# Cross-attention block with layer norms and per-expert GELU feed-forward layers

A Trainium2 kernel in raw Bass, and a series of changes to it. Each change is traced through the code, then its result is given.

Every engine runs `batches`, which calls `body` for b = -1 to B, so the projections of the next batch ("fills") run beside the scores and heads of the current one in STEPS = 12 steps. TensorE forms the projections, the scores and the expert products from HI and LO halves in PSUM; ACT copies the HI half out, DVE subtracts to get LO, Pool stores `q_stage`, `k_stage` and `x1T` to scratch in HBM, and SP gathers them back. Layer-norm statistics go from ACT's `square` into the scratch that `fold_in` names, through DVE's `fold` into `part`, out by Pool's `store_sums`, back by SP's `load_sums`, and through DVE's `moments` into rows that are stored and broadcast. Then `experts` runs the feed-forward layers in buffers of the attention phase; `hid`, for one, lies over `q_stage`. All order between engines and DMAs comes from counted semaphores.

## The inputs

The reference program's inputs, by name, type and shape:

~~~text
x: float32 [16, 224, 512]
ctx_1024: float32 [16, 750, 512]
g_xattn: float32 [1]
g_ffn: float32 [1]
L0_xattn_Wq: float32 [512, 512]
L0_xattn_Wk: float32 [512, 512]
L0_xattn_Wv: float32 [512, 512]
L0_xattn_Wo: float32 [512, 512]
L0_ffn_w1: float32 [8, 512, 2048]
L0_ffn_b1: float32 [8, 2048]
L0_ffn_w2: float32 [8, 2048, 512]
L0_ffn_b2: float32 [8, 512]
~~~

## The kernel

This version passes the check below. Parts that the changes do not touch are left out, as marked.

~~~python
from contextlib import ExitStack
import concourse.bass as bass
from concourse import mybir
F32 = mybir.dt.float32
F32R = mybir.dt.float32r
I32 = mybir.dt.int32
ALU = mybir.AluOpType
ACT = mybir.ActivationFunctionType
P = 128
HI, LO = 0, 1
TERMS = ((HI, HI), (HI, LO), (LO, HI))
RSQRT_SEED = float(0x5F3759DF)
EPS = 1e-5
def rsqrt_steps(nc, y, v, tmp, var):
    yield lambda: nc.vector.tensor_scalar(v, var, EPS, None, ALU.add)
    yield lambda: nc.vector.tensor_scalar(y.bitcast(I32), v.bitcast(I32), -0.5, RSQRT_SEED, ALU.mult, ALU.add)
    for _ in range(3):
        yield lambda: nc.vector.scalar_tensor_tensor(out=tmp, in0=y, scalar=-0.5, in1=y, op0=ALU.mult, op1=ALU.mult)
        yield lambda: nc.vector.tensor_tensor(tmp, tmp, v, ALU.mult)
        yield lambda: nc.vector.scalar_tensor_tensor(out=y, in0=tmp, scalar=1.5, in1=y, op0=ALU.add, op1=ALU.mult)
RSQRT_STEPS = 11
FOLD_STEPS = 6
MOMENT_STEPS = 3
def flamingo_block(nc, io, scr, out):
    B, L, D = io["x"].shape
    KT = D // P
    S = 3 * io["ctxT"].shape[3] // KT
    HEADS = 4
    HD = P // HEADS
    LT = L // 2
    SC = S // 3
    ST = S // 6
    STEPS = KT * 3
    SCALE = float(HD) ** -0.5
    E, C, _, _ = io["w1"].shape
    FC = 2 * P
    T = B * L // E
    NB = T // L
    COPIES = 3
    TB = 32
    LB = L // TB
    AHEAD = 6
    RING = 6
    VISIT = STEPS // 2
# ... lines 45 to 47 left out
    FILL = [(1, "K", 0), (1, "O", 0), (2, "K", 1), (2, "O", 1), (3, "K", 2), (3, "V", 2),
# ... lines 49 to 51 left out
    FILL_FIRST = [(0, "K", 6), (1, "T", 0), (1, "T", 1), (2, "Q", 0), (3, "Q", 1), (4, "K", 7), (5, "K", 8), (6, "K", 9),
# ... lines 53 to 55 left out
    FILL_LAST = [(0, "K", 0), (0, "K", 1), (1, "K", 2), (1, "O", 0), (2, "K", 3), (2, "V", 2), (3, "O", 1),
                 (3, "V", 3), (4, "V", 4), (5, "V", 5), (6, "K", 4), (7, "K", 5)]
    K_FIRST = {i: n + 1 for n, i in enumerate(i for _, k, i in FILL_FIRST if k == "K")}
    BANK = {(k, i): g % 3 for g, (_, k, i) in enumerate(FILL)}
    BANK_FIRST = {(k, i): g % 3 for g, (_, k, i) in enumerate(FILL_FIRST)}
    BANK_0 = {(k, i): g % 3 for g, (_, k, i) in enumerate(FILL_0)}
    BANK_BESIDE = {(k, i): g % 3 for g, (_, k, i) in enumerate(FILL_LAST)} | {("K", 4): 2, ("K", 5): 2}
    BANK_LAST = {("O", 0): 0, ("O", 1): 1}
    W_HI = {3: (4, 5), 5: (6, 7)}
    W_LO = {0: (2,), 1: (3,), 3: (4, 5), 5: (6, 7)}
    TURNS = {("T", 0): 24, ("Q", 0): 15}
    CTX_HI = {1: 2}
    CTX_LO = {1: 1, 2: 2}
    CTX_SPLITS = {5: 0, 6: 1, 7: 2}
    FOLD_AT = {-1: {7: (0,)}, 0: {6: (0,)}, B - 2: {3: (1,)}, B - 1: {4: (1,)}, B: {10: (1,)}}
    FOLD_USUAL = {3: (1,), 4: (0,)}
    HIDDEN_AT = {7: [(0, 0, 0)], 8: [(0, 0, 1)], 9: [(0, 1, 0)], 10: [(0, 1, 1)], 12: [(1, 0, 0), (1, 0, 1)]}
    def known(b, value):
        return isinstance(b, int) and b == value
# ... lines 75 to 84 left out
    def fills_at(b, s):
        return [(k, i) for t, k, i in fills(b) if t == s]
    def bank_of(b, kind, i):
        if known(b, 0):
            return BANK_0[kind, i]
        if known(b, B - 1):
            return BANK_BESIDE[kind, i]
        return (BANK_FIRST if known(b, -1) else BANK)[kind, i]
    def target(b, kind, i):
        return {"K": b + (i + AHEAD) // STEPS, "V": b + (i < 2), "Q": b + (i < KT), "T": b + 1}.get(kind, b - 1)
    def nth(kind, b, i):
        if kind == "K":
            return K_FIRST[i] if known(b, -1) else STEPS * b + AHEAD + i + 1
        return {"V": 6, "Q": KT, "T": 2, "O": 2}[kind] * target(b, kind, i) + tile_of(kind, i) + 1
    def tile_of(kind, i):
        return i % KT if kind == "Q" else i % 6 if kind == "V" else i
    def step_of(i):
        return (i + AHEAD) % STEPS
    def attends(b):
        return not isinstance(b, int) or 0 <= b < B
    def follows(b):
        return not isinstance(b, int) or b > 0
    def prepares(b, ahead=1):
        return not isinstance(b, int) or b + ahead < B
    def folds_at(b, s):
        return FOLD_AT.get(b, FOLD_USUAL).get(s, ())
    def whiches(b):
        return [w for s in range(STEPS) for w in folds_at(b, s)]
    def nth_fold(b, which):
        return sum(len(whiches(n)) for n in range(-1, b)) + whiches(b).index(which) + 1
    def own(eng):
        eng.nop(nofuse=True)
    def at(eng, sem_, value):
        if not isinstance(value, int) or value > 0:
            eng.wait_ge(sem_, value)
    def alone(eng, sem_, value):
        at(eng, sem_, value)
        own(eng)
    def batches(eng, body):
        body(-1, -1, 1)
        body(0, 0, 0)
        body(1, 0, 1)
        for h in range(1, (B - 2) // 2):
            body(2 * h, h, 0)
            body(2 * h + 1, h, 1)
        body(B - 2, (B - 2) // 2, 0)
        body(B - 1, (B - 2) // 2, 1)
        body(B, B // 2, 0)
    def experts(eng, body):
        body(0)
        body(1)
        with eng.Fori(2, E - 1) as e:
            body(e)
        body(E - 1)
    with ExitStack() as ctx:
        def sb(name, shape, dt=F32):
            return ctx.enter_context(nc.sbuf_tensor(name, shape, dt))
        def sem(name):
            return ctx.enter_context(nc.semaphore(name))
        scores_ps = ctx.enter_context(nc.psum_tensor("scores_ps", [P, HEADS, 512], F32))
        heads_ps = ctx.enter_context(nc.psum_tensor("heads_ps", [P, 512], F32))
        fill_ps = ctx.enter_context(nc.psum_tensor("fill_ps", [P, 3, 512], F32))
# ... lines 147 to 179 left out
        HALF = (KT // 2) * D
# ... lines 181 to 184 left out
        SLOT = HEADS * 2 * L
        assert T <= D and KT * FC == 2 * D == HALF and HALF <= 3 * 2 * SC and 2 * T == 4 * L
        def v_place(par, i):
            return 6 + i if i < 2 and par else i
        def halves_in(slot):
            return min(2 * len(w), -(-SLOT * (slot + 1) // HALF))
        def raw_of(e, m, c):
            if known(e, 0) and m == 1 and c < 2:
                return x_raw[:, 0:HALF] if c == 0 else ctx_raw[:].rearrange("p r s -> p (r s)")[:, 0:HALF]
            if m == 1:
                return v_flat[:, c % 2 * HALF:(c % 2 + 1) * HALF]
            return v_flat[:, 2 * HALF:3 * HALF] if c % 2 == 0 else probs_flat[:, 2 * SLOT:2 * SLOT + HALF]
        def w_tile(e, m, c):
            return raw_of(e, m, c).rearrange("p (t f) -> p t f", t=KT if m == 1 else 2)
        w1 = w["V"][:].rearrange("p a t d -> p (a t d)").rearrange("p (s a t f) -> p s a t f", s=2, a=2, t=KT)
        w2 = w["K"][:].rearrange("p a t d -> p (a t d)").rearrange("p (s a t d) -> p s a t d", s=2, a=2, t=2)
        xt = w["Q"][:].rearrange("p a t d -> p (a t d)")[:, 0:2 * KT * T].rearrange("p (a t l) -> p a t l", a=2, t=KT)
        xt_raw = [ctx_raw[:, r, 0:2 * T].rearrange("p (t l) -> p t l", t=2) for r in range(2)]
        hid = q_stage[:].rearrange("p r h l -> p (r h l)").rearrange("p (k l) -> p k l", k=2).bitcast(F32)
        hid_hl = ctx_hl[:].rearrange("p c a t s -> p (c a t s)")[:, 0:8 * T].rearrange("p (s a k l) -> p s a k l", s=2, a=2, k=2)
        norm = xnT[:].rearrange("p a t l -> p (a t l)")[:, 0:2 * T].rearrange("p (a l) -> p a l", a=2).bitcast(F32)
        q_flat = q_stage[:].rearrange("p r h l -> p (r h) l").bitcast(F32)
        def fold_in(b):
            return x_t if known(b, B) else q_flat
        outT = probs_flat[:, 0:KT * T].rearrange("p (t l) -> p t l", t=KT)
        resT = probs_flat[:, SLOT:SLOT + KT * T].rearrange("p (t l) -> p t l", t=KT)
        y_ps = scores_ps
        hid_ps = [fill_ps[:, 0, :], fill_ps[:, 1, :], fill_ps[:, 2, :], heads_ps[:]]
        def fill_bank(b, kind, i):
            return scores_ps[:, BANK_LAST[kind, i], :] if known(b, B) else fill_ps[:, bank_of(b, kind, i), :]
        def ctx_chunk(c, a):
            return ctx_hl[:, c, a].rearrange("p t s -> p (t s)")
        s_w_in = [sem(f"w_in{r}") for r in range(2 * len(w))]
# ... lines 218 to 224 left out
        s_bn, s_aggr, s_rsqrt = sem("bn_x"), sem("aggr_x"), sem("rsqrt_step")
        s_sq, s_fold, s_part_st, s_gath_in = sem("squares"), sem("fold_step"), sem("part_stored"), sem("gath_in")
        s_tot, s_mom, s_stat, s_clear = sem("totals"), sem("moment_step"), sem("stat_rows"), sem("cleared")
        s_xT_in, s_mr_in, s_x_cent, s_x_norm = sem("xT_in"), sem("x_mr_in"), sem("x_centred"), sem("x_normed")
# ... lines 229 to 250 left out
        def chunk_place(par, c):
            return (3 * par + c) % 2
        def chunk_round(h, par, c):
            return 3 * h + (3 * par + c) // 2
        @block.sync
        def _(sp):
            def load_ctx(n, h, par, c):
                alone(sp, s_ctx_lo, 3 * n + c - 1)
                place = chunk_place(par, c)
                sp.dma_start(ctx_raw[:, place], io["ctxT"][bass.ds(n, 1), c].rearrange("a p s -> p (a s)")
                             ).then_inc(s_ctx_in[place], 16)
            def gather_k(n, j):
                r = j % 3
                alone(sp, s_k_st[j % RING], 16 * (2 * n + j // RING + 1))
                alone(sp, s_scores, STEPS * n + j - 2)
                for t, half in enumerate((HI, LO, HI)):
                    sp.dma_start(k_st3[t * HD:(t + 1) * HD, r].bitcast(F32),
                                 scr["k"][j % RING, half].rearrange("(j p) s -> p j s", p=HD)).then_inc(s_k_in[r], 16)
            def gather_q(n, mt):
                r = mt % 2
                alone(sp, s_q_st[mt], 16 * (n + 1))
                alone(sp, s_scores, STEPS * n + 3 * (mt - 2) + 3)
                for t, half in enumerate((HI, HI, LO)):
                    sp.dma_start(q_st3[t * HD:(t + 1) * HD, r].bitcast(F32),
                                 scr["q"][mt, half].rearrange("(j p) l -> p j l", p=HD)).then_inc(s_q_in[r], 16)
            def load_w(n):
                sp.dma_start(w_raw[n], io[f"W{'KQVO'[n // 2]}T"][n % 2]).then_inc(s_w_in[n], 16)
            def body(b, h, par):
                nh, npar = (h, 1) if par == 0 else (h + 1, 0)
                for s in range(STEPS):
                    if s + 2 < STEPS and attends(b):
                        gather_k(b, s + 2)
                    if s + 2 >= STEPS and prepares(b):
                        gather_k(b + 1, s + 2 - STEPS)
                    if attends(b) and s in (0, 3, 6):
                        gather_q(b, s // 3 + 1)
                    if prepares(b) and s == 10:
                        gather_q(b + 1, 0)
                    if known(b, B - 1) and s == 0:
                        expert_start()
                    if known(b, B - 1) and s == 5:
                        load_w1(0, 1)
                    if attends(b) and prepares(b) and s in (1, 2, 6):
                        load_ctx(b + 1, nh, npar, {1: 0, 2: 1, 6: 2}[s])
                    if s == {-1: 4, 0: 5}.get(b, 2) and prepares(b, 2):
                        load_xT(b + 2)
                    if s == {-1: 10, 0: 8}.get(b, 7) and not known(b, B):
                        load_sums(b)
                    if s == (11 if known(b, B - 1) else 7) and attends(b):
                        load_residual(b)
                    if s == 2 and known(b, 0):
                        load_mr(1)
                    if s == 11 and not known(b, -1) and prepares(b, 2):
                        load_mr(b + 2)
            def load_xT(n):
                if n == 1:
                    alone(sp, full["T"], 2)
                alone(sp, s_x_lo, n - 1)
                sp.dma_start(x_t, io["xT"][bass.ds(n, 1)].rearrange("a p t l -> p (a t) l")).then_inc(s_xT_in, 16)
            def load_mr(n):
                alone(sp, s_x_norm, n - 1)
                alone(sp, s_stat_st, 16 * n)
                for m in range(2):
                    sp.dma_start(x_mr[:, m, :], scr["stat"][n, m * L:(m + 1) * L].partition_broadcast(P)).then_inc(s_mr_in, 16)
            def load_residual(b):
                alone(sp, s_x1T_st, 16 * b)
                if b > 0:
                    alone(sp, s_fold, FOLD_STEPS * nth_fold(b, 1))
                sp.dma_start(x_res[:], io["xT"][b]).then_inc(s_xr_in, 16)
            def load_sums(b):
                alone(sp, s_part_st, 16 * (b + 2))
                alone(sp, s_tot, b + 1)
                sp.dma_start(gath[:], scr["part"].rearrange("(g i) c -> i g c", i=TB)).then_inc(s_gath_in, 16)
            def load_xt(e):
                if known(e, 0):
                    alone(sp, s_ctx_lo, 3 * B)
                    alone(sp, s_x1T_st, 16 * NB)
                alone(sp, s_xt_lo, 2 * e)
                if known(e, 1):
                    alone(sp, s_x1T_st, 16 * B)
                for half in range(2):
                    for i in range(NB):
                        sp.dma_start(xt_raw[half][:, :, i * L:(i + 1) * L],
                                     scr["x1T"][bass.ds(e * NB + i, 1), :, half * KT // 2:(half + 1) * KT // 2, :]
                                     .rearrange("b p t l -> p (b t) l")).then_inc(s_xt_in, 16)
            def load_norm(e):
# ... lines 337 to 359 left out
            def load_w2(e, c):
                alone(sp, s_ew_lo[2], C * e + c - 1)
                if known(e, 0):
                    alone(sp, s_av, STEPS * B)
                sp.dma_start(raw_of(e, 2, c), io["w2"][bass.ds(e, 1), c].rearrange("a p d -> p (a d)")
                             ).then_inc(s_ew_in[2, c % 2], 16)
            def load_b1(e):
                alone(sp, s_gelu, 2 * C * e)
                sp.dma_start(b1[:], io["b1"][bass.ds(e, 1)].rearrange("a p f -> p (a f)")).then_inc(s_b1_in, 16)
            def expert_start():
                load_xt(0)
                load_norm(0)
                load_w1(0, 0)
                load_b1(0)
            def expert(e):
                for c in range(C):
                    if known(e, 0) and c == 0:
                        load_w1(0, 2)
                    if not (known(e, 0) and c < 3):
                        load_w1(e, c)
                    if c == 0 and not known(e, 0):
                        load_b1(e)
                    load_w2(e, c)
                    if known(e, 0) and c == 2:
                        load_sums(B)
                    if c == 2:
                        alone(sp, s_gb2, e)
                        sp.dma_start(b2[:], io["b2"][bass.ds(e, 1)].rearrange("a p f -> p (a f)")).then_inc(s_b2_in, 16)
                    if c == 3 and not known(e, E - 1):
                        load_xt(e + 1)
                        load_norm(e + 1)
                    if c == 5:
                        if known(e, 0):
# ... lines 393 to 395 left out
                        for i in range(NB):
                            sp.dma_start(resT[:, :, i * L:(i + 1) * L],
                                         scr["x1T"][bass.ds(e * NB + i, 1)].rearrange("b p t l -> p (b t) l")
                                         ).then_inc(s_res_in, 16)
            load_ctx(0, 0, 0, 0)
# ... lines 401 to 420 left out
        def _(pool):
            nc.gpsimd.memset(ident[:], 0.0).then_inc(s_ident, 1)
            pool.wait_ge(s_ident, 1)
            nc.gpsimd.affine_select(out=ident[:], in_=ident[:], compare_op=ALU.not_equal, fill=1.0, base=0,
                                    pattern=[[-1, P]], channel_multiplier=1).then_inc(s_ident, 1)
            nc.gpsimd.memset(part[:], 0.0).then_inc(s_clear, 1)
            nc.gpsimd.memset(st_col[:], 0.0).then_inc(s_clear, 1)
            def store_q(b, i):
                n, mt = target(b, "Q", i), i % KT
                alone(pool, done["Q"], nth("Q", b, i))
                at(pool, s_q_in[mt % 2], 16 * COPIES * (2 * n + mt // 2 - 1))
                own(pool)
                pool.dma_start(scr["q"][mt].rearrange("h p l -> p h l"), q_stage[:, mt % 2].bitcast(F32)
                               ).then_inc(s_q_st[mt], 16)
            def store_k(b, i):
                n, j = target(b, "K", i), step_of(i)
# ... lines 437 to 439 left out
                pool.dma_start(scr["k"][j % RING].rearrange("h p s -> p h s"), k_stage[:, j % 3].bitcast(F32)
                               ).then_inc(s_k_st[j % RING], 16)
            def body(b, h, par):
                if known(b, 0):
                    store_stats(-1)
                for s in range(STEPS):
                    for kind, i in fills_at(b, s):
# ... lines 447 to 450 left out
                        if (kind, i) == ("O", 1):
                            alone(pool, s_x1, 2 * b)
                            pool.dma_start(scr["x1T"][b - 1], x1T).then_inc(s_x1T_st, 16)
                    if whiches(b) and s == max(FOLD_AT.get(b, FOLD_USUAL)):
                        store_sums(b)
                    if s == (9 if known(b, 0) else 8) and attends(b):
                        store_stats(b)
            def store_sums(b):
                alone(pool, s_fold, FOLD_STEPS * nth_fold(b, whiches(b)[-1]))
                if b > -1:
                    alone(pool, s_gath_in, 16 * (b + 1))
                pool.dma_start(scr["part"], part[:].rearrange("p w h k -> p (w h k)")).then_inc(s_part_st, 16)
            def store_stats(b):
                alone(pool, s_stat, b + 2)
                pool.dma_start(scr["stat"][b + 2].rearrange("(c i) -> c i", i=TB), st_row[:]).then_inc(s_stat_st, 16)
            batches(pool, body)
            store_stats(B)
            with pool.Fori(0, E - 1) as e:
                alone(pool, s_out, KT * e + KT)
                pool.dma_start(out[bass.ds(e, 1)].rearrange("a p t l -> p (a t) l"), outT).then_inc(s_stored, 16)
            pool.wait_ge(s_stat_st, 16 * (B + 2))
            pool.wait_ge(s_part_st, 16 * (B + 2))
            pool.wait_ge(s_x1T_st, 16 * B)
            for r in range(RING):
                pool.wait_ge(s_k_st[r], 16 * 2 * B)
            for mt in range(KT):
                pool.wait_ge(s_q_st[mt], 16 * B)
            pool.wait_ge(s_stored, 16 * (E - 1))
        @block.tensor
        def _(pe):
            def three_terms(out_, lhsT, rhs, halves=None):
                for kt in range(KT):
                    if halves is not None and kt % (KT // 2) == 0:
                        pe.wait_ge(s_w_lo, halves + 2 * kt // KT + 1)
                    for t, (a, c) in enumerate(TERMS):
# ... lines 486 to 503 left out
            def scores(b, s):
                mt = s // 3
                slot, r = mt % 2, s % 3
                if s % 3 == 0:
                    pe.wait_ge(s_q_in[slot], 16 * COPIES * (2 * b + mt // 2 + 1))
                pe.wait_ge(s_k_in[r], 16 * COPIES * (4 * b + s // 3 + 1))
                at(pe, s_probs, STEPS * b + s)
                for t in range(2):
                    for j in range(HEADS):
                        last = pe.matmul(scores_ps[0:ST, j, t * L:(t + 1) * L], k_st3[:, r, j, t * ST:(t + 1) * ST],
                                         q_st3[:, slot, j, :], start=True, stop=True)
                last.then_inc(s_scores, 1)
            def heads(b, par, h):
                if h == 0:
                    pe.wait_ge(done["V"], 6 * (b + 1))
                at(pe, s_o_lo, 2 * b + h)
                for mt in (2 * h, 2 * h + 1):
                    cols = slice(mt % 2 * L, (mt % 2 + 1) * L)
                    for pair in range(3):
                        step = 3 * mt + pair
                        pe.wait_ge(s_probs, STEPS * b + step + 1)
                        for t in range(2):
                            for j in range(HEADS):
                                last = pe.matmul(heads_ps[j * HD:(j + 1) * HD, cols],
                                                 v_sb[0:ST, v_place(par, 2 * pair + t), mt * P + j * HD:mt * P + (j + 1) * HD],
                                                 probs[0:ST, step % VISIT, j, t * L:(t + 1) * L],
                                                 start=(pair == 0 and t == 0), stop=(pair == 2 and t == 1))
                        last.then_inc(s_av, 1)
            def fill(b, kind, i):
                bank_free(b, kind, i)
# ... lines 534 to 568 left out
                else:
# ... lines 570 to 573 left out
                    for half in range(2):
                        dt = 2 * i + half
                        last = three_terms(ps[:, half * L:(half + 1) * L],
                                           lambda kt, a: w["O"][:, a, kt, dt * P:(dt + 1) * P], lambda kt, a: oT[:, a, kt, :])
                last.then_inc(full[kind], 1)
            def body(b, h, par):
                for s in range(STEPS):
                    if attends(b):
                        scores(b, s)
                    if s == 0 and follows(b):
                        heads(b - 1, 1 - par, 1)
                    if s == VISIT and attends(b):
                        heads(b, par, 0)
                    for kind, i in fills_at(b, s):
                        if known(b, -1) and (kind, i) in TURNS:
                            turns(TURNS[kind, i])
                        fill(b, kind, i)
                    if known(b, B - 1) or known(b, B) and s == 0:
                        for c, k, half in HIDDEN_AT.get(s + STEPS * (b - B + 1), ()):
                            hidden(0, c, k, (half,))
                    if known(b, B) and s == 3:
                        hidden(0, 1, 1)
                        hidden(0, 2, 0)
                        hidden(0, 2, 1)
            def turns(n):
                for _ in range(n):
                    pe.transpose(heads_ps[:, 0:P], ident[:], ident[:])
            def hidden(e, c, k, halves=(0, 1)):
                slot = c % 2
                if 0 not in halves:
                    hidden_half(e, c, k, 1)
                    return
                if k == 0:
                    pe.wait_ge(s_ew_lo[1], C * e + c + 1)
                    if c == 0:
                        pe.wait_ge(s_xt_lo, 2 * (e + 1))
                bank = 2 * (c % 2) + k
                if known(e, 0) and bank == 3 and c == 1:
                    pe.wait_ge(s_o_lo, 2 * B)
                elif known(e, 0) and c < 2:
                    kind, i = [(kind, i) for _, kind, i in fills(B - 1) if bank_of(B - 1, kind, i) == bank][-1]
                    pe.wait_ge(done[kind], nth(kind, B - 1, i))
                at(pe, s_gelu, 2 * (C * e + c - 2) + k + 1)
                for half in halves:
                    hidden_half(e, c, k, half)
            def hidden_half(e, c, k, half):
                slot, bank = c % 2, 2 * (c % 2) + k
                for kt in range(half * KT // 2, (half + 1) * KT // 2):
                    for t, (a, d) in enumerate(TERMS):
                        last = pe.matmul(hid_ps[bank][:, 0:T], w1[:, slot, a, kt, k * P:(k + 1) * P], xt[:, d, kt, :],
                                         start=(kt == 0 and t == 0), stop=(kt == KT - 1 and t == 2))
                if half == 1:
                    last.then_inc(s_hid_full, 1)
            def y(e, c):
                slot = c % 2
                pe.wait_ge(s_ew_lo[2], C * e + c + 1)
                pe.wait_ge(s_h_lo, C * e + c + 1)
                if c == 0:
                    at(pe, s_out, KT * e)
                    if known(e, 0):
                        pe.wait_ge(s_x1, 2 * B)
                for dt in range(KT):
                    for k in range(2):
                        for t, (a, d) in enumerate(TERMS):
                            last = pe.matmul(y_ps[:, dt, 0:T], w2[:, slot, a, k, dt * P:(dt + 1) * P],
                                             hid_hl[:, slot, d, k, :], start=(c == 0 and k == 0 and t == 0),
                                             stop=(c == C - 1 and k == 1 and t == 2))
                    last.then_inc(s_y, 1)
            def expert(e):
                for c in range(C + 1):
# ... lines 644 to 653 left out
        def _(act):
            def ctx_hi(n, h, par, c):
                act.wait_ge(s_ctx_in[chunk_place(par, c)], 16 * (chunk_round(h, par, c) + 1))
                at(act, full["K"], STEPS * (n - 1) + 9 + c + 1)
                at(act, full["V"], 6 * (n - 1) + 2 * (c + 1))
                nc.scalar.copy(ctx_chunk(c, HI), ctx_raw[:, chunk_place(par, c)]).then_inc(s_ctx_hi, 1)
            def w_hi(n):
                act.wait_ge(s_w_in[n], 16)
                nc.scalar.copy(w["KQVO"[n // 2]][:, HI, (n % 2) * KT // 2:(n % 2 + 1) * KT // 2, :],
                               w_raw_3d[n]).then_inc(s_w_hi, 1)
# ... lines 664 to 670 left out
            def o_hi(b, h):
                act.wait_ge(s_av, STEPS * b + VISIT * (h + 1))
                if h == 0:
                    at(act, full["O"], 2 * b)
                nc.scalar.copy(oT[:, HI, 2 * h:2 * h + 2, :], heads_ps[:, 0:2 * L].rearrange("p (t l) -> p t l", l=L)
                               ).then_inc(s_o_hi, 1)
            def leave(b, kind, i):
# ... lines 678 to 682 left out
                if kind == "T":
                    nc.scalar.copy(xnT[:, HI, :, i * LT:(i + 1) * LT],
                                   ps[:, 0:KT * LT].rearrange("p (t l) -> p t l", l=LT)).then_inc(hi["T"], 1)
                elif kind == "K":
                    j = step_of(i)
                    at(act, s_k_st[(j - 3) % RING], 16 * (2 * n + (j - 3) // RING + 1))
                    nc.scalar.copy(k_stage[:, j % 3, HI, :], ps[:, 0:SC]).then_inc(hi["K"], 1)
                elif kind == "Q":
                    mt = i % KT
                    at(act, s_q_st[(mt - 2) % KT], 16 * (n + mt // 2))
                    if i == (2 if known(b, -1) else 0) and whiches(b):
                        act.wait_ge(s_fold, FOLD_STEPS * nth_fold(b, whiches(b)[-1]))
                    nc.scalar.copy(q_stage[:, i % 2, HI, :], ps[:, 0:L]).then_inc(hi["Q"], 1)
                else:
                    raise AssertionError("values leave by leave_v")
            def square(b, which):
                k = nth_fold(b, which)
                if which == 0:
                    act.wait_ge(s_xT_in, 16 * (b + 2))
                else:
                    act.wait_ge(s_x1, 2 * b)
                if known(b, B):
                    act.wait_ge(s_ew_lo[1], 1)
                elif known(b, -1):
                    for mt in range(2):
                        act.wait_ge(s_q_st[mt], 16)
                else:
                    for mt in range(KT):
                        act.wait_ge(s_q_st[mt], 16 * (b + 1))
                at(act, s_fold, FOLD_STEPS * (k - 1))
                nc.scalar.activation(fold_in(b), x_t if which == 0 else x1T, ACT.Square).then_inc(s_sq, 1)
            def leave_v(b, par, i):
                act.wait_ge(full["V"], nth("V", b, i))
                at(act, s_av, STEPS * b)
                nc.scalar.copy(v_sb[0:ST, v_place(1 - par if i < 2 else par, i % 6), :], fill_bank(b, "V", i)[0:ST, :]).then_inc(done["V"], 1)
            def body(b, h, par):
                nh, npar = (h, 1) if par == 0 else (h + 1, 0)
                for s in range(STEPS):
                    if attends(b):
                        sigmoid(b, s)
                    if attends(b):
                        for which in folds_at(b, s):
                            square(b, which)
# ... lines 726 to 734 left out
                    if s == (4 if known(b, 0) else 1) and attends(b) and prepares(b):
                        act.wait_ge(s_x_norm, b + 1)
                        act.wait_ge(full["Q"], KT * (b + 1))
                        nc.scalar.copy(xnT[:, HI], x_t).then_inc(s_x_hi, 1)
                    if known(b, -1):
                        for which in folds_at(b, s):
# ... lines 741 to 766 left out
            def xt_hi(e):
                at(act, s_hid_full, 2 * C * e)
                if known(e, 0):
                    act.wait_ge(full["Q"], 4 * B)
                for half in range(2):
                    act.wait_ge(s_normed, 2 * e + half + 1)
                    nc.scalar.copy(xt[:, HI, 2 * half:2 * half + 2, :], xt_raw[half]).then_inc(s_xt_hi, 1)
            def e_hi(e, m, c):
                slot = c % 2
# ... lines 776 to 784 left out
            def gelu(e, c):
                if c == 0:
                    act.wait_ge(s_b1_in, 16 * (e + 1))
                    if known(e, 0):
                        for mt in range(KT):
                            act.wait_ge(s_q_st[mt], 16 * B)
                at(act, s_h_lo, C * e + c)
                for k in range(2):
                    act.wait_ge(s_hid_full, 2 * (C * e + c) + k + 1)
                    nc.scalar.activation(hid[:, k, :], hid_ps[2 * (c % 2) + k][:, 0:T], ACT.Gelu_apprx_tanh,
                                         bias=b1[:, 2 * c + k:2 * c + k + 1]).then_inc(s_gelu, 1)
# ... lines 796 to 812 left out
        def _(dve):
            def ctx_lo(n, par, c):
                dve.wait_ge(s_ctx_hi, 3 * n + c + 1)
                nc.vector.tensor_tensor(ctx_chunk(c, LO), ctx_raw[:, chunk_place(par, c)], ctx_chunk(c, HI).bitcast(F32),
                                        ALU.subtract).then_inc(s_ctx_lo, 1)
            def w_lo(n):
                dve.wait_ge(s_w_hi, n + 1)
                part = w["KQVO"[n // 2]][:, :, (n % 2) * KT // 2:(n % 2 + 1) * KT // 2, :]
                nc.vector.tensor_tensor(part[:, LO], w_raw_3d[n], part[:, HI].bitcast(F32),
                                        ALU.subtract).then_inc(s_w_lo, 1)
            def rsqrt(done_, k, var, y, tmp):
                for i, step in enumerate(rsqrt_steps(nc, var, y, tmp, var)):
                    step().then_inc(done_, 1)
                    dve.wait_ge(done_, k + i + 1)
            def ln_first():
# ... lines 828 to 836 left out
                for t in range(2):
                    last = nc.vector.tensor_scalar(x_rows[:, t, :], x_rows[:, t, :], mv[:, 0, t:t + 1],
                                                   mv[:, 1, t:t + 1], ALU.subtract, ALU.mult)
                last.then_inc(s_xn, 1)
            def fold(b, which):
                k = FOLD_STEPS * (nth_fold(b, which) - 1)
                src = x_t if which == 0 else x1T
                t = fold_in(b)
                pair = t.rearrange("p (w h) l -> p w h l", h=2)
                if known(b, -1):
                    dve.wait_ge(s_clear, 2)
                dve.wait_ge(s_sq, nth_fold(b, which))
                nc.vector.tensor_tensor(t[:, 0:2], t[:, 0:2], t[:, 2:4], ALU.add).then_inc(s_fold, 1)
                dve.wait_ge(s_fold, k + 1)
                nc.vector.tensor_tensor(t[:, 2:4], src[:, 0:2], src[:, 2:4], ALU.add).then_inc(s_fold, 1)
                dve.wait_ge(s_fold, k + 2)
                nc.vector.tensor_tensor(pair[:, :, 0], pair[:, :, 0], pair[:, :, 1], ALU.add).then_inc(s_fold, 1)
                dve.wait_ge(s_fold, k + 3)
                for h in range(2):
                    nc.vector.transpose(pair[:, h, 1], pair[:, h, 0]).then_inc(s_fold, 1)
                if b > -1:
                    dve.wait_ge(s_part_st, 16 * (b + 1))
                dve.wait_ge(s_fold, k + 5)
                nc.vector.tensor_reduce(part[:, which], pair[:, :, 1].rearrange("p w (k i) -> p w k i", i=TB),
                                        axis=mybir.AxisListType.X, op=ALU.add).then_inc(s_fold, 1)
            def moments(b):
                k = b + 1
                lo, n = min(whiches(b)), len(whiches(b))
                ws = slice(lo, lo + n)
                mean, var = st4[:, ws, 0], st4[:, ws, 1]
                tmp = ntmp[0:TB, ws]
                dve.wait_ge(s_gath_in, 16 * (b + 2))
                at(dve, s_stat, k)
                nc.vector.tensor_reduce(tot[:].rearrange("p w h k -> p (w h k)")[:, 2 * LB * lo:2 * LB * (lo + n)],
                                        gath[:, :, 2 * LB * lo:2 * LB * (lo + n)].rearrange("p g c -> p c g"),
                                        axis=mybir.AxisListType.X, op=ALU.add).then_inc(s_tot, 1)
                dve.wait_ge(s_tot, k + 1)
                m = MOMENT_STEPS * k
                nc.vector.tensor_scalar(mean, tot[:, ws, 1], 1.0 / D, None, ALU.mult).then_inc(s_mom, 1)
                dve.wait_ge(s_mom, m + 1)
                nc.vector.tensor_tensor(tmp, mean, mean, ALU.mult).then_inc(s_mom, 1)
                dve.wait_ge(s_mom, m + 2)
                nc.vector.scalar_tensor_tensor(out=var, in0=tot[:, ws, 0], scalar=1.0 / D, in1=tmp, op0=ALU.mult,
                                               op1=ALU.subtract).then_inc(s_mom, 1)
                dve.wait_ge(s_mom, m + 3)
                rsqrt(s_rsqrt, RSQRT_STEPS * (k + 1), var, nv[0:TB, ws], tmp)
                if k > 0:
                    dve.wait_ge(s_stat_st, 16 * k)
                nc.vector.transpose(st_row[:], st_col[:]).then_inc(s_stat, 1)
            def x_norm(n):
                dve.wait_ge(s_xT_in, 16 * n)
                dve.wait_ge(s_mr_in, 32 * n)
                bc = [x_mr[:, m, :].unsqueeze(1).broadcast_to([P, KT, L]) for m in range(2)]
                nc.vector.tensor_tensor(x_t, x_t, bc[0], ALU.subtract).then_inc(s_x_cent, 1)
                dve.wait_ge(s_x_cent, n)
                nc.vector.tensor_tensor(x_t, x_t, bc[1], ALU.mult).then_inc(s_x_norm, 1)
            def x_lo(n):
                dve.wait_ge(s_x_hi, n)
                nc.vector.tensor_tensor(xnT[:, LO], x_t, xnT[:, HI].bitcast(F32), ALU.subtract).then_inc(s_x_lo, 1)
            def o_lo(b, h):
                dve.wait_ge(s_o_hi, 2 * b + h + 1)
                nc.vector.tensor_tensor(oT[:, LO, 2 * h:2 * h + 2, :], heads_ps[:, 0:2 * L].rearrange("p (t l) -> p t l", l=L),
                                        oT[:, HI, 2 * h:2 * h + 2, :].bitcast(F32), ALU.subtract).then_inc(s_o_lo, 1)
            def leave(b, kind, i):
# ... lines 901 to 915 left out
                elif kind == "O":
# ... lines 917 to 922 left out
                    nc.vector.scalar_tensor_tensor(out=x1T[:, tiles], in0=ps[:, 0:2 * L].rearrange("p (t l) -> p t l", l=L),
                                                   scalar=gate[:, 0:1], in1=x_res[:, tiles], op0=ALU.mult,
                                                   op1=ALU.add).then_inc(s_x1, 1)
            def body(b, h, par):
                nh, npar = (h, 1) if par == 0 else (h + 1, 0)
                for s in range(STEPS):
# ... lines 929 to 969 left out
            def xt_lo(e):
                for half in range(2):
                    dve.wait_ge(s_xt_hi, 2 * e + half + 1)
                    nc.vector.tensor_tensor(xt[:, LO, 2 * half:2 * half + 2, :], xt_raw[half],
                                            xt[:, HI, 2 * half:2 * half + 2, :].bitcast(F32), ALU.subtract
                                            ).then_inc(s_xt_lo, 1)
            def e_lo(e, m, c):
                slot = c % 2
                wm = w1 if m == 1 else w2
                dve.wait_ge(s_ew_hi[m], C * e + c + 1)
                nc.vector.tensor_tensor(wm[:, slot, LO], w_tile(e, m, c), wm[:, slot, HI].bitcast(F32), ALU.subtract
                                        ).then_inc(s_ew_lo[m], 1)
            def split_hidden(e, c):
                slot = c % 2
                dve.wait_ge(s_gelu, 2 * (C * e + c + 1))
                at(dve, s_y, KT * (C * e + c - 1))
                if known(e, 0) and c == 0:
                    dve.wait_ge(full["K"], 12 * B)
                    dve.wait_ge(full["V"], 6 * B)
                nc.vector.tensor_copy(hid_hl[:, slot, HI], hid).then_inc(s_h_hi, 1)
                dve.wait_ge(s_h_hi, C * e + c + 1)
                nc.vector.tensor_tensor(hid_hl[:, slot, LO], hid, hid_hl[:, slot, HI].bitcast(F32), ALU.subtract
                                        ).then_inc(s_h_lo, 1)
            def normalise(e):
                dve.wait_ge(s_xt_in, 16 * 2 * NB * (e + 1))
                dve.wait_ge(s_norm_in, 32 * NB * (e + 1))
                bc = [norm[:, m, :].unsqueeze(1).broadcast_to([P, KT // 2, T]) for m in range(2)]
                for half in range(2):
                    nc.vector.tensor_tensor(xt_raw[half], xt_raw[half], bc[0], ALU.subtract).then_inc(s_centred, 1)
                for half in range(2):
                    dve.wait_ge(s_centred, 2 * e + half + 1)
                    nc.vector.tensor_tensor(xt_raw[half], xt_raw[half], bc[1], ALU.mult).then_inc(s_normed, 1)
            def add_bias(e):
                dve.wait_ge(s_b2_in, 16 * (e + 1))
# ... lines 1004 to 1018 left out
            def expert(e):
                first = known(e, 0)
                if not first:
                    xt_lo(e)
                    e_lo(e, 1, 0)
                    leave_y(e - 1)
                for c in range(2 if first else 0, C):
                    if c + 1 < C:
                        e_lo(e, 1, c + 1)
                    e_lo(e, 2, c)
                    split_hidden(e, c)
                    if first and c == 3:
                        moments(B)
                    if c == 5 and not known(e, E - 1):
                        normalise(e + 1)
                    if c == 6:
                        add_bias(e)
            ctx_lo(0, 0, 0)
            w_lo(0)
            w_lo(1)
            ln_first()
            batches(dve, body)
            experts(dve, expert)
            leave_y(E - 1)
def build(nc, io, out):
    B, L, D = io["x"].shape
    S = 3 * io["ctxT"].shape[3] * 128 // D
    scr = {
        "k": nc.dram_tensor("k_scr", (6, 2, 128, S // 3), F32).ap(),
        "q": nc.dram_tensor("q_scr", (4, 2, 128, L), F32).ap(),
        "x1T": nc.dram_tensor("x1T_scr", (B, 128, D // 128, L), F32).ap(),
        "part": nc.dram_tensor("part_scr", (128, 4 * (L // 32)), F32).ap(),
        "stat": nc.dram_tensor("stat_scr", (B + 3, 32 * 32), F32).ap(),
    }
    flamingo_block(nc, io, scr, out)
def kernel(x, ctx_1024, g_xattn, g_ffn, L0_xattn_Wq, L0_xattn_Wk, L0_xattn_Wv, L0_xattn_Wo, L0_ffn_w1, L0_ffn_b1,
# ... lines 1055 to 1059 left out
    E, F = L0_ffn_b1.shape
    D = L0_ffn_b2.shape[1]
    B, S, _ = ctx_1024.shape
    def halves(wt):
        return np.asarray(wt).T.reshape(2, 2, 128, D).transpose(0, 2, 1, 3).reshape(2, 128, 2 * D)
# ... lines 1065 to 1081 left out
    for name, a in laid.items():
        a = np.ascontiguousarray(np.asarray(a))
        arrays[f"{name}_in"] = a
        io[name] = nc.dram_tensor(f"{name}_in", a.shape, mb.dt.from_np(a.dtype), kind="ExternalInput").ap()
    out = nc.dram_tensor("out", (E, 128, D // 128, x.shape[0] * x.shape[1] // E), mb.dt.from_np(np.asarray(x).dtype), kind="ExternalOutput").ap()
# ... lines 1087 to 1091 left out
~~~

## The check

Each version is built for the chip and then run in the instruction-level simulator with its race detector on. The run must end, and the outputs must be finite and agree with the reference within bounds. A version can fail by a data race (a PSUM bank conflict among them), a semaphore race, a deadlock, NaN or inf, wrong values, a read of memory that it has not written, or a refusal by the build. The simulator fills memory that was never written with NaN and refuses most reads of bytes that still belong to an earlier tile.

## Change 1, to the kernel above

This one passes the check and is taken as given; some later changes start from it.

~~~diff
--- before.py
+++ after.py
@@ -205,7 +205,7 @@
         norm = xnT[:].rearrange("p a t l -> p (a t l)")[:, 0:2 * T].rearrange("p (a l) -> p a l", a=2).bitcast(F32)
         q_flat = q_stage[:].rearrange("p r h l -> p (r h) l").bitcast(F32)
         def fold_in(b):
-            return x_t if known(b, B) else q_flat
+            return x_t if known(b, B) else x1T if b < 1 else q_flat
         outT = probs_flat[:, 0:KT * T].rearrange("p (t l) -> p t l", t=KT)
         resT = probs_flat[:, SLOT:SLOT + KT * T].rearrange("p (t l) -> p t l", t=KT)
         y_ps = scores_ps
@@ -294,9 +294,11 @@
                         load_ctx(b + 1, nh, npar, {1: 0, 2: 1, 6: 2}[s])
                     if s == {-1: 4, 0: 5}.get(b, 2) and prepares(b, 2):
                         load_xT(b + 2)
-                    if s == {-1: 10, 0: 8}.get(b, 7) and not known(b, B):
+                    if known(b, 0) and s == 0:
+                        load_sums(-1)
+                    if s == (8 if known(b, 0) else 7) and attends(b):
                         load_sums(b)
-                    if s == (11 if known(b, B - 1) else 7) and attends(b):
+                    if s == {0: 9, B - 1: 11}.get(b, 7) and attends(b):
                         load_residual(b)
                     if s == 2 and known(b, 0):
                         load_mr(1)
@@ -314,8 +316,7 @@
                     sp.dma_start(x_mr[:, m, :], scr["stat"][n, m * L:(m + 1) * L].partition_broadcast(P)).then_inc(s_mr_in, 16)
             def load_residual(b):
                 alone(sp, s_x1T_st, 16 * b)
-                if b > 0:
-                    alone(sp, s_fold, FOLD_STEPS * nth_fold(b, 1))
+                alone(sp, s_fold, FOLD_STEPS * nth_fold(b, 1 if b > 0 else 0))
                 sp.dma_start(x_res[:], io["xT"][b]).then_inc(s_xr_in, 16)
             def load_sums(b):
                 alone(sp, s_part_st, 16 * (b + 2))
@@ -380,7 +381,7 @@
                     if c == 0 and not known(e, 0):
                         load_b1(e)
                     load_w2(e, c)
-                    if known(e, 0) and c == 2:
+                    if known(e, 0) and c == 4:
                         load_sums(B)
                     if c == 2:
                         alone(sp, s_gb2, e)
@@ -690,7 +691,7 @@
                 elif kind == "Q":
                     mt = i % KT
                     at(act, s_q_st[(mt - 2) % KT], 16 * (n + mt // 2))
-                    if i == (2 if known(b, -1) else 0) and whiches(b):
+                    if i == 0 and b > 0 and whiches(b):
                         act.wait_ge(s_fold, FOLD_STEPS * nth_fold(b, whiches(b)[-1]))
                     nc.scalar.copy(q_stage[:, i % 2, HI, :], ps[:, 0:L]).then_inc(hi["Q"], 1)
                 else:
@@ -703,10 +704,7 @@
                     act.wait_ge(s_x1, 2 * b)
                 if known(b, B):
                     act.wait_ge(s_ew_lo[1], 1)
-                elif known(b, -1):
-                    for mt in range(2):
-                        act.wait_ge(s_q_st[mt], 16)
-                else:
+                elif b > 0:
                     for mt in range(KT):
                         act.wait_ge(s_q_st[mt], 16 * (b + 1))
                 at(act, s_fold, FOLD_STEPS * (k - 1))
@@ -1027,7 +1025,7 @@
                         e_lo(e, 1, c + 1)
                     e_lo(e, 2, c)
                     split_hidden(e, c)
-                    if first and c == 3:
+                    if first and c == 5:
                         moments(B)
                     if c == 5 and not known(e, E - 1):
                         normalise(e + 1)
~~~

## Change 2, on top of change 1

This one passes the check and is taken as given; a later change starts from it.

~~~diff
--- before.py
+++ after.py
@@ -294,11 +294,9 @@
                         load_ctx(b + 1, nh, npar, {1: 0, 2: 1, 6: 2}[s])
                     if s == {-1: 4, 0: 5}.get(b, 2) and prepares(b, 2):
                         load_xT(b + 2)
-                    if known(b, 0) and s == 0:
-                        load_sums(-1)
-                    if s == (8 if known(b, 0) else 7) and attends(b):
+                    if s == {-1: 10, 0: 8}.get(b, 7) and not known(b, B):
                         load_sums(b)
-                    if s == {0: 9, B - 1: 11}.get(b, 7) and attends(b):
+                    if s == (11 if known(b, B - 1) else 7) and attends(b):
                         load_residual(b)
                     if s == 2 and known(b, 0):
                         load_mr(1)
~~~

## Change 3, on top of change 1

~~~diff
--- before.py
+++ after.py
@@ -704,7 +704,10 @@
                     act.wait_ge(s_x1, 2 * b)
                 if known(b, B):
                     act.wait_ge(s_ew_lo[1], 1)
-                elif b > 0:
+                elif known(b, -1):
+                    for mt in range(2):
+                        act.wait_ge(s_q_st[mt], 16)
+                else:
                     for mt in range(KT):
                         act.wait_ge(s_q_st[mt], 16 * (b + 1))
                 at(act, s_fold, FOLD_STEPS * (k - 1))
~~~

The change puts back the waits on `s_q_st` in `square` for `b` = -1 and 0, where the fold's scratch is `x1T`. Two things are to be checked: whether `s_q_st[0]` and `s_q_st[1]` reach 16 without ACT work queued behind `square(-1, 0)`, and whether all four `s_q_st` semaphores reach 16 without ACT work queued behind `square(0, 0)`.

`square(-1, 0)` stands at step 7 and now waits for `s_q_st[0]` and `s_q_st[1]` ≥ 16, raised by Pool's `store_q` for tiles that `FILL_FIRST` has at steps 2 and 3. Those stores wait for `done["Q"]` ≥ 1 and 2 and skip a negative `s_q_in` count; ACT's copies of the two tiles skip their store wait, 16 * 0. Neither needs a fold.

`square(0, 0)` asks all four for 16. It already waits for `s_xT_in` ≥ 32, hence for `load_xT(2)` at SP's step 5, and SP passes `gather_q(0, 0)`, `gather_q(0, 1)` and `gather_q(0, 2)` with their `s_q_st` waits before that. For tile 3, ACT's step 4 has waited for `full["Q"]` ≥ 4, and the store's `s_q_in` count is 48 * 0. The tile's copy is ahead of step 6 on ACT: the kernel above carries these same four waits on the same ACT order, and they can be met only so. Both squares get their counts and then write `x1T`, which no Q store reads.

Verdict: it passes the check.

Result: the version passed the check.

## Change 4, on top of change 2

~~~diff
--- before.py
+++ after.py
@@ -379,7 +379,7 @@
                     if c == 0 and not known(e, 0):
                         load_b1(e)
                     load_w2(e, c)
-                    if known(e, 0) and c == 4:
+                    if known(e, 0) and c == 2:
                         load_sums(B)
                     if c == 2:
                         alone(sp, s_gb2, e)
@@ -689,7 +689,7 @@
                 elif kind == "Q":
                     mt = i % KT
                     at(act, s_q_st[(mt - 2) % KT], 16 * (n + mt // 2))
-                    if i == 0 and b > 0 and whiches(b):
+                    if i == (2 if known(b, -1) else 0) and whiches(b):
                         act.wait_ge(s_fold, FOLD_STEPS * nth_fold(b, whiches(b)[-1]))
                     nc.scalar.copy(q_stage[:, i % 2, HI, :], ps[:, 0:L]).then_inc(hi["Q"], 1)
                 else:
~~~

The change issues `load_sums(B)` at `c == 2` instead of `c == 4`, and makes the Q copies at `b` = -1 and 0 wait on `s_fold` again. Two things are to be checked: whether `s_part_st` and `s_tot` reach `load_sums(B)`'s values without loads queued behind it on SP, and whether each awaited fold can finish without ACT work queued behind the waiting Q copy.

`load_sums(B)` waits for `s_part_st` ≥ 16 * (B + 2) and `s_tot` ≥ B + 1. The last store is Pool's `store_sums(B)`, after `fold(B, 1)` and `s_gath_in` ≥ 16 * (B + 1), fed by `load_sums(B - 1)` in body B - 1; the last total comes from `moments(B - 1)`. `fold(B, 1)` runs in DVE's `batches`, and its square awaits `s_x1` and `s_ew_lo[1]` ≥ 1, whose chunk `expert_start` loads. DVE takes up w1 chunk 3 and w2 chunk 2 only in `expert(0)`, after `batches`. Nothing SP loads behind this point is needed, and `moments(B)` reads the data at `c == 5`.

The copy with i == 2 at -1 waits for `s_fold` ≥ 6, the copy with i == 0 at 0 for 12. `square(-1, 0)` needs `load_xT(1)`; `square(0, 0)` needs `load_xT(2)` of SP's step 5 and the first fold. `load_residual(0)`, held at step 7, is behind both loads. The kernel above carries these two waits on the same ACT order, and they can be met only with the squares ahead of the copies.

Verdict: it passes the check.

Result: the version passed the check.

## Change 5, to the kernel above

~~~diff
--- before.py
+++ after.py
@@ -843,8 +843,6 @@
                 src = x_t if which == 0 else x1T
                 t = fold_in(b)
                 pair = t.rearrange("p (w h) l -> p w h l", h=2)
-                if known(b, -1):
-                    dve.wait_ge(s_clear, 2)
                 dve.wait_ge(s_sq, nth_fold(b, which))
                 nc.vector.tensor_tensor(t[:, 0:2], t[:, 0:2], t[:, 2:4], ALU.add).then_inc(s_fold, 1)
                 dve.wait_ge(s_fold, k + 1)
~~~

The change removes DVE's wait on `s_clear` from the opening `fold`, so no wait there names Pool's memsets of `part` and `st_col`. Two things are to be checked: whether the memset of `part` is ordered before `fold`'s `tensor_reduce` into `part`, and whether the memset of `st_col` is ordered before `moments` writes its statistics and transposes `st_col` into `st_row`.

Pool's memsets of `part` and `st_col` each add 1 to `s_clear`, and no other printed line waits on it. The opening fold's `tensor_reduce` into `part[:, 0]` is held by `s_sq` ≥ 1 and `s_fold` ≥ 5. Behind `s_sq` stands `square(-1, 0)`, which waits for `s_xT_in` and for `s_q_st[0]` and `s_q_st[1]` ≥ 16. Those two count the landing of DMAs that Pool issued after the memsets. The Trainium skill, in "GPSIMD Engine Reference", says that an instruction's completion gates what waits on its own semaphore and does not hold back the next Pool instruction. Nothing therefore orders the zeros before the sums, and both are writes to `part`; zeros landing second would wipe a sum that `store_sums(-1)` sends out.

`st_col` loses its order in the same way: `moments(-1)` waits for `s_gath_in` ≥ 16, reached through Pool's store of `part`, again a DMA's count. That place is met later, because the store waits for `s_fold` ≥ 6, the increment of the reduce.

Verdict: it fails with a data race.

Result: the version failed with a data race.

~~~text
RaceCondition: Single-core race (core 0)
WRITE(part) without proper synchronization with prior op WRITE(part) which is Pool instruction #8, but this WRITE is only synchronized with Pool instructions through #7.
Prior Instruction I-2753 :  PL Memset out=[dt.float32@part_set:[[28, 128], [1, 28]]] mode=Const constant=0  update:S[cleared]++1
Current Instruction I-18158 : DVE TensorReduce wait:S[fold_step]>=5 out=[dt.float32@part_set:[[28, 128], [1, 14]]] in=[dt.float32@q_stage_set+224:[[896, 128], [448, 2], [32, 7], [1, 32]]] op=AluOpType.add axis=AxisListType.X  update:S[fold_step]++1
~~~

## Change 6, on top of change 1

~~~diff
--- before.py
+++ after.py
@@ -316,7 +316,8 @@
                     sp.dma_start(x_mr[:, m, :], scr["stat"][n, m * L:(m + 1) * L].partition_broadcast(P)).then_inc(s_mr_in, 16)
             def load_residual(b):
                 alone(sp, s_x1T_st, 16 * b)
-                alone(sp, s_fold, FOLD_STEPS * nth_fold(b, 1 if b > 0 else 0))
+                if b > 0:
+                    alone(sp, s_fold, FOLD_STEPS * nth_fold(b, 1))
                 sp.dma_start(x_res[:], io["xT"][b]).then_inc(s_xr_in, 16)
             def load_sums(b):
                 alone(sp, s_part_st, 16 * (b + 2))
~~~

The change drops the wait on `s_fold` from `load_residual(0)` and keeps it for later batches. Two things are to be checked: whether the load into `x_res` at `b` = 0 is still ordered after `fold(0, 0)`'s last use of `x1T`, and whether `load_sums(0)`, earlier in SP's order, waits on an `s_part_st` value that only a store after that fold can produce.

`load_residual(0)` keeps only `s_x1T_st` ≥ 0, which `at` skips, so no wait of its own orders the load into `x_res` against the fold in `x1T`. SP issues it at step 9 of body 0. `load_sums(0)` stands at step 8, and SP must pass its `alone(sp, s_part_st, 16 * (b + 2))` before it can issue anything behind.

At `b` = 0 that wait is for 32. Each `store_sums` adds 16, so 32 takes both `store_sums(-1)` and `store_sums(0)`. `store_sums(1)` can lend nothing, as it waits for `s_gath_in` ≥ 32, which `load_sums(0)` itself feeds. `store_sums(0)` is issued after `s_fold` ≥ 6 * 2 = 12. Each fold makes six increments, and the twelfth is the `tensor_reduce` of `fold(0, 0)`, the last instruction to read its scratch in `x1T`. Reduce, store, SP's wait and the residual load therefore follow one another. For `b` > 0 the wait on `fold(b, 1)` stays as printed.

Verdict: it passes the check.

Result: the version passed the check.

## Change 7, to the kernel above

~~~diff
--- before.py
+++ after.py
@@ -703,10 +703,7 @@
                     act.wait_ge(s_x1, 2 * b)
                 if known(b, B):
                     act.wait_ge(s_ew_lo[1], 1)
-                elif known(b, -1):
-                    for mt in range(2):
-                        act.wait_ge(s_q_st[mt], 16)
-                else:
+                elif b > 0:
                     for mt in range(KT):
                         act.wait_ge(s_q_st[mt], 16 * (b + 1))
                 at(act, s_fold, FOLD_STEPS * (k - 1))
~~~

The change removes `square`'s waits on `s_q_st` at `b` = -1 and 0, while `fold_in` still returns `q_flat` there. Two things are to be checked: whether `square(-1, 0)` writes `q_flat` only after Pool's stores of the first two Q tiles have read `q_stage`, and whether `square(0, 0)` writes it only after the stores of all four tiles have.

`square(-1, 0)` is left with `s_xT_in` ≥ 16 and an `s_fold` count of 0, and it writes the whole of `q_flat`, both slots of `q_stage`. Pool's `store_q` DMAs for tiles 0 and 1, filled at steps 2 and 3, read those slots and raise `s_q_st[0]` and `s_q_st[1]` by 16 at their end. ACT's own copies of these tiles ask `s_q_st` for 16 * 0. `s_xT_in` comes from `load_xT(1)`, which waits for `full["T"]` ≥ 2 at SP's step 4; SP's first wait on `s_q_st`, in `gather_q(0, 0)`, is at step 10. So the square at step 7 knows nothing of the store's end, and the DMA can send squares of x out as tile 0.

`square(0, 0)` waits for `s_xT_in` ≥ 32, and `load_xT(2)` at step 5 stands behind `gather_q(0, 0)` to `gather_q(0, 2)`, which cover tiles 0 to 2. `gather_q(0, 3)` is at step 6, so no printed wait ahead of the square names tile 3's store. This lies one body later; the opening square races first.

Verdict: it fails with a data race.

Result: the version failed with a data race.

~~~text
RaceCondition: Single-core race (core 0)
WRITE(q_stage) without proper synchronization with prior op READ(q_stage) that updates q_stored0 to 16, but this WRITE only waited on q_stored0 >= 0. The prior op is SDMA packets on SWDGE queue 0 (qPoolDynamic) engines 0,1,2,3,4,5,6,7,8,9,10,11,12,13,14,15 (#1 on engine 0).
Prior Instruction I-2762 :  PL DMACopy out=[dt.float32@q_scr_set:[[224, 128], [28672, 2], [1, 224]]] in=[dt.float32@q_stage_set:[[896, 128], [224, 2], [1, 224]]] queue=qPoolDynamic mode=Copy oob_is_err=True cce_op=AluOpType.bypass single_packet=False ant_dge_precooked=False  update:S[q_stored0]+=16
Current Instruction I-15441 : ACT Activation wait:S[xT_in]>=16 out=[dt.float32@q_stage_set:[[896, 128], [1, 896]]] in=[dt.float32@x_raw_set:[[1024, 128], [1, 896]], 0, 1, 0] func=ActivationFunctionType.Square  update:S[squares]++1
~~~

## Change 8, on top of change 1

~~~diff
--- before.py
+++ after.py
@@ -691,7 +691,7 @@
                 elif kind == "Q":
                     mt = i % KT
                     at(act, s_q_st[(mt - 2) % KT], 16 * (n + mt // 2))
-                    if i == 0 and b > 0 and whiches(b):
+                    if i == (2 if known(b, -1) else 0) and whiches(b):
                         act.wait_ge(s_fold, FOLD_STEPS * nth_fold(b, whiches(b)[-1]))
                     nc.scalar.copy(q_stage[:, i % 2, HI, :], ps[:, 0:L]).then_inc(hi["Q"], 1)
                 else:
~~~

The change makes the Q copies in `leave` at `b` = -1 and 0 wait on `s_fold` again, although those folds use `x1T`. Two things are to be checked: whether `fold(-1, 0)` can end without ACT work queued behind the copy with `i == 2`, and whether `fold(0, 0)` can end without ACT work queued behind the copy with `i == 0`.

At -1 the copy with i == 2 waits for `s_fold` ≥ 6 * 1. `fold(-1, 0)` needs Pool's two `s_clear` counts and `s_sq` ≥ 1; the rest is its own DVE chain. `square(-1, 0)` at step 7 waits only for `s_xT_in` ≥ 16, from `load_xT(1)` at SP's step 4. The printed part of `FILL_FIRST` reaches step 6, and its only Q tiles are Q 0 and Q 1. The kernel above carries the same wait on the same ACT order, where it can be met only with the square ahead of the copy.

At 0 the copy with i == 0 waits for 12. `square(0, 0)`, at ACT's step 6, needs `s_fold` ≥ 6 and `s_xT_in` ≥ 32. `load_xT(2)` at SP's step 5 needs `s_x_lo` ≥ 1, through ACT's copy to `xnT` at step 4 and `load_mr(1)` at SP's step 2. That needs `moments(-1)`, whose `load_sums(-1)` SP issues at step 0. ACT's share of the chain is steps 4 and 6, and the kernel above's same wait shows the copy behind them. Both waits end.

Verdict: it passes the check.

Result: the version passed the check.

## Change 9, on top of change 1

~~~diff
--- before.py
+++ after.py
@@ -1025,7 +1025,7 @@
                         e_lo(e, 1, c + 1)
                     e_lo(e, 2, c)
                     split_hidden(e, c)
-                    if first and c == 5:
+                    if first and c == 3:
                         moments(B)
                     if c == 5 and not known(e, E - 1):
                         normalise(e + 1)
~~~

The change runs `moments(B)` on DVE at `c == 3` instead of `c == 5`, with `load_sums(B)` still issued at `c == 4`. Two things are to be checked: whether everything SP issues up to `load_sums(B)` waits only on DVE work ahead of `moments(B)`, and whether the store of `part` that `load_sums(B)` awaits needs no DVE work behind `moments(B)`.

Ahead of `load_sums(B)` on SP, `load_w2(0, 4)` waits for `s_ew_lo[2]` ≥ 3, reached by DVE's `e_lo(0, 2, 2)` at `c == 2`. `load_w1(0, 4)` feeds `e_lo(0, 1, 4)`, which DVE runs at `c == 3` before `moments(B)`. `load_xt(1)` waits for `s_xt_lo` ≥ 2, from `xt_lo(0)`, which is not in `expert(0)` but earlier. `load_norm(1)` precedes `load_sums(B)` in the version it starts from too; there DVE's round `c == 4` opens with `e_lo(0, 1, 5)`, whose chunk SP loads only in round 5. So no SP wait up to `load_sums(B)` names DVE work past `split_hidden(0, 3)`, which is ahead of `moments(B)`.

`load_sums(B)` awaits `s_part_st` ≥ 16 * (B + 2), whose last 16 come from `store_sums(B)`. That store waits for `fold(B, 1)` and for `s_gath_in` ≥ 16 * (B + 1), fed by `load_sums(B - 1)` in body B - 1. `s_tot` ≥ B + 1 comes from `moments(B - 1)`. Fold and moments run in `batches(dve, body)`, ahead of `experts(dve, expert)`, so the gather lands and `moments(B)` proceeds.

Verdict: it passes the check.

Result: the version passed the check.
